# Post-norm transformer layer with banded attention and a ternary-weight feed-forward network

A Trainium2 kernel in raw Bass, and a series of changes to it. Each change is traced through the code, then its result is given.

The kernel works through 16 batch rows in a software pipeline: `steps` runs two lead-in steps and a few unrolled ones around a `Fori` loop, and each step handles four quads of four heads, with scores of one row beside projections of the next and the feed-forward part of the previous. sp moves data, and its `stack` DMAs place the high and low parts of queries and keys in 48 rows of half c of `SQ` and `SK[c]`, while the `nmt` DMAs put the negated row maxima into rows 124 to 127 of `SQ`. pe weaves `scores` and `max_scores` matmuls between the side work, act does the exponentials and copies, dve the maxima, differences and statistics, and pool the masks and part of the layer norms. Counting semaphores order all of it: `s_stf` and `s_mxf` rise by 12 a quad, `s_stk[v]` by 96 a row, and `s_const` counts the instructions that set up the constants.

## The inputs

The reference program's inputs, by name, type and shape:

~~~text
L0_attn_x: float32 [16, 512, 256]
L0_attn_Wqkv: float32 [256, 768]
L0_attn_bqkv: float32 [768]
L0_attn_Wout: float32 [256, 256]
L0_attn_bout: float32 [256]
L0_ffn_W1: float32 [1024, 256]
L0_ffn_b1: float32 [1024]
L0_ffn_W2: float32 [256, 1024]
L0_ffn_b2: float32 [256]
~~~

## The kernel

This version passes the check below. Parts that the changes do not touch are left out, as marked.

~~~python
from contextlib import ExitStack
import concourse.bass as bass
from concourse import mybir
F32 = mybir.dt.float32
F32R = mybir.dt.float32r
ALU = mybir.AluOpType
ACT = mybir.ActivationFunctionType
P = 128
B, S, D = 16, 512, 256
H, DH, W = 16, 16, 128
FF = 1024
NB = S // W
KC = D // P
FC = FF // P
QUADS = H // 4
TB = S // P
EPS = 1e-5
SCALE = 1.0 / 16.0
MASKED = -1e30
CONSTANTS = 11
PCOL = {1: (0, 384, 0, 384), 2: (768, 384, 128, 384), 3: (1536, 512, 256, 256), 0: (1792, 512, 0, 256)}
PW = 2560
SIDE = [
    [("qk", 0), "nmt", "pva", "pvb", "ut", ("vp", 0), ("ot", 0), ("ot", 1), ("qk", 1), ("op", 0), ("op", 1)],
    [("ln1", 0), ("ln1", 1), ("ln1", 2), ("vp", 1), "nmt", ("ln1", 3), "pva", "pvb", ("x1", 0), ("x1", 1),
     ("qk", 2), ("x1", 2), ("x1", 3), "ut", ("qk", 3), ("x1t", 0), ("x1t", 1), ("f1", 0, 0)],
    [("f1", 0, 1), "nmt", ("f1", 0, 2), "pva", "pvb", ("f1", 0, 3), "ut", ("f2", 0), ("f1", 1, 0)],
    [("f1", 1, 1), "nmt", ("xs", 0), "xr", ("ln2", 0), ("ln2", 1), ("f1", 1, 2), ("xs", 1), "pva", "pvb",
     ("f1", 1, 3), "ut", ("f2", 1), ("ln2", 2), ("ln2", 3)],
]
COST = {"qk": (3072, 6), "vp": (3072, 12), "op": (3072, 12), "ut": (1024, 4), "ot": (1024, 4), "x1t": (1024, 4),
        "nmt": (256, 1), "f1": (2560, 10), "f2": (8192, 32), "pva": (1300, 1), "pvb": (1300, 1)}
UNITS = 12
BLOCKS = ((1,), (2,), (3, 0))
N_MAX = 3
SCORES_AT = (0.72, 0.88)
MAXIMA_AT = (0.36, 0.88)
LAG = {"ln1": 1, "ln2": 1, "qk": 1, "ot": 1, "x1t": 0, "f1": 0, "op": 1, "ut": 0, "f2": 1}
N_SHARED = 6 - N_MAX
USES_BANK = {"pva", "ut", "qk", "ot", "op", "vp", "x1t", "f1", "f2", "nmt"}
POST = {"ot", "op", "ln1", "x1", "x1t", "f1", "f2", "ln2"}
def name_of(step):
    return step if isinstance(step, str) else step[0]
def banks():
    out, n = {}, 0
    for v in range(QUADS):
        for step in SIDE[v]:
            if name_of(step) in USES_BANK:
                out[(v, step)] = n % N_SHARED
                n += 1
        out[(v, "pvb")] = out[(v, "pva")]
    return out
NEEDS = {"ot": "ut", "op": "ot", "f1": "x1t", "f2": "f1"}
def weave():
    out = []
    for v in range(QUADS):
        total = sum(COST.get(name_of(s), (0, 0))[0] for s in SIDE[v])
        units = [((i + SCORES_AT[0]) / UNITS * total * SCORES_AT[1], "scores", i) for i in range(UNITS)]
        units += [((i + MAXIMA_AT[0]) / UNITS * total * MAXIMA_AT[1], "max", i) for i in range(UNITS)]
        units.sort()
        at, slot = 0, []
        for s in SIDE[v]:
            cost, places = COST.get(name_of(s), (0, 0))
            slot.append([(int((pos - at) / cost * places), kind, i)
                         for pos, kind, i in units if cost and at <= pos < at + cost])
# ... lines 66 to 68 left out
BANK = banks()
WOVEN = weave()
def stages(at):
    if at is None:
        return True, True, True, True
    return 0 <= at < B, 1 <= at <= B, 0 <= at + 1 < B, 0 <= at + 2 < B
def row_of(v, step, at):
    attn, post, nxt, nxt2 = stages(at)
    name = name_of(step)
    if name in POST:
        return (-1, None) if post else None
    if name in ("qk", "vp"):
        return (1, None) if nxt else None
    if name == "xs":
        return (2, None) if nxt2 else None
    if name == "xr":
        return (0, None) if attn else None
    if name == "nmt":
        if v < 3:
            return (0, v + 1) if attn else None
        return (1, 0) if nxt else None
    if v == 0:
        return (-1, 3) if post else None
    return (0, v - 1) if attn else None
def max_quad(v, at):
    attn, _, nxt, _ = stages(at)
    if v < 2:
        return (0, v + 2) if attn else None
    return (1, v - 2) if nxt else None
def dve_order(v):
    out, late, maxima = [], [], 0
    def due(now):
        while late and late[0][0] <= now:
            out.append(("side", late.pop(0)[1]))
    for step, woven in zip(SIDE[v], WOVEN[v]):
        while late and (any(name_of(s) == NEEDS.get(name_of(step)) for _, s in late)
                        or name_of(step) in USES_BANK and len(late) >= N_SHARED):
            out.append(("side", late.pop(0)[1]))
        for _, kind, i in woven:
# ... lines 108 to 116 left out
def steps(eng, step):
    for at in (-2, -1, 0, 1):
        step(at, at)
    with eng.Fori(2, B - 2) as b:
        step(b, None)
    for at in (B - 2, B - 1, B):
        step(at, at)
def in_register(eng, count):
    if isinstance(count, int):
        return count
    reg = eng.alloc_register()
    eng.reg_mov(reg, count)
    return eng.snap(reg)
def postln_layer(nc, xT, x, wqkv, bqk, bv, wout, bout, w1T, b1, w2T, b2, out):
    ctx = ExitStack()
    with ctx:
        def sb(name, shape, dt=F32):
            return ctx.enter_context(nc.sbuf_tensor(name, shape, dt))
        def sem(name):
            return ctx.enter_context(nc.semaphore(name))
        WQKV = [sb("wqkv_hi", [P, KC, 3 * D], F32R), sb("wqkv_lo", [P, KC, 3 * D], F32R)]
        WOUT = [sb("wout_hi", [P, KC, D], F32R), sb("wout_lo", [P, KC, D], F32R)]
# ... lines 139 to 142 left out
        BQK = sb("bqk", [P, 4])
        BV = sb("bv_cols", [P, KC])
        BOUT = sb("bout_rep", [P, D])
        B2 = sb("b2_rep", [P, D])
        IDN = sb("identity", [P, P])
        ONES = ONES2[:, :].bitcast(F32)
        BAND = sb("band", [P, 3 * W])
        XRAW = sb("x_raw", [P, KC, S])
        XT = [sb("xT_hi", [P, KC, S], F32R), sb("xT_lo", [P, KC, S], F32R)]
        QK = [[sb(f"qk{j}_hi", [P, S], F32R), sb(f"qk{j}_lo", [P, S], F32R)] for j in range(4)]
        SQ = sb("q_stack", [P, 8, S], F32R)
        SK = [sb("k_stack_top", [P, 8, S], F32R), sb("k_stack_bottom", [P, 8, S], F32R)]
        VN = sb("v_next", [P, TB, D])
        VAUG = sb("v_aug", [P, QUADS, TB, 4, 32])
        PR = sb("probs", [P, 2, 2, PW])
        U = sb("u", [P, S])
        RC = sb("recip", [P, TB * 4])
        ON = sb("o_norm", [P, TB, D])
        OT = [sb("oT_x1T_hi", [P, KC, S], F32R), sb("oT_x1T_lo", [P, KC, S], F32R)]
        X1T = OT
        Y = sb("y", [P, TB, D])
        X1 = sb("x1", [P, TB, D])
        HID = [sb("hid_hi", [P, FC, S // 2], F32R), sb("hid_lo", [P, FC, S // 2], F32R)]
        RMAX = sb("rmax", [P, 4, NB])
        NMW = sb("neg_max", [P, 72])
        NM = NMW[:, 0:8 * NB].rearrange("p (a g n) -> p a g n", a=2, g=4)
        NMT = sb("neg_maxT", [8 * NB, W], F32R)
        ST = sb("ln_stats", [P, TB, 6])
        MV1 = sb("ln1_mv", [P, TB, 2])
        MV2 = sb("ln2_mv", [P, TB, 2])
        VE = sb("var_eps", [P, TB])
        HALF = sb("minus_half", [P, TB])
# ... lines 175 to 178 left out
        SUMS = sb("abs_sums_thresholds", [P, 8])
        ABS, THR = SUMS[:, 0:3], SUMS[:, 4:8]
        def bank(name):
            return ctx.enter_context(nc.psum_tensor(name, [P, 512], F32))
        PST = [bank("st_a"), bank("st_b")]
        PMX = [bank(f"mx{i}") for i in range(N_MAX)]
        PG = [bank(f"shared{n}") for n in range(N_SHARED)]
        FLAT = "p c n -> p (c n)"
        PRF = PR[:, 1].rearrange("p g w -> p (g w)")
        HALF_W = KC * FF // 2
        WQRAW = PRF[:, 0:KC * 3 * D].rearrange("p (c n) -> p c n", c=KC)
        WORAW = PRF[:, KC * 3 * D:KC * 4 * D].rearrange("p (c n) -> p c n", c=KC)
# ... lines 191 to 194 left out
        QTMP = X1T[0][:, :, :].rearrange(FLAT)
        QUANTISED = [(1, 0), (1, 1), (0, 1), (0, 0)]
# ... lines 197 to 200 left out
        s_ones = sem("ones_in_k_stack")
        s_const = sem("constants")
        s_blank = sem("blank_constants")
        s_dconst = sem("threshold_steps")
# ... lines 205 to 207 left out
        s_abs = sem("abs_sums_done")
        s_gam = sem("abs_totals_full")
        s_thr = sem("thresholds_done")
        s_wsplit_h = sem("weights_hi")
# ... lines 212 to 221 left out
        s_va = sem("v_aug_done")
        s_stk = [sem(f"stack_in{v}") for v in range(4)]
        s_mxf = sem("max_scores_full")
        s_mxr = sem("max_read")
        s_nmh = sem("neg_max_hi")
        s_nm = sem("neg_max_done")
        s_nmtf = sem("neg_maxT_full")
        s_nmt = sem("neg_maxT_done")
        s_nmin = [sem(f"neg_max_in{v}") for v in range(4)]
        s_stf = sem("scores_full")
        s_exp = sem("exp_done")
        s_mask = sem("mask_done")
# ... lines 234 to 237 left out
        s_on = sem("o_norm_done")
        s_otf = sem("oT_full")
        s_oth = sem("oT_hi_done")
        s_otl = sem("oT_lo_done")
        s_xr = sem("x_residual_in")
        s_xrb = sem("x_residual_biased")
        s_opf = sem("out_proj_full")
        s_y = sem("y_done")
        s_st1 = sem("ln1_stats_done")
        s_mv1 = sem("ln1_mv_done")
        s_ve = sem("var_eps_done")
        s_rs1 = sem("ln1_rstd_done")
        s_nmr = sem("neg_mean_rstd")
        s_x1 = sem("x1_done")
        s_x1tf = sem("x1T_full")
        s_x1h = sem("x1T_hi_done")
        s_x1l = sem("x1T_lo_done")
        s_x1b = sem("x1_biased")
        s_f1f = sem("ffn1_full")
        s_hh = sem("hidden_hi_done")
        s_hl = sem("hidden_lo_done")
        s_f2f = sem("ffn2_full")
        s_z = sem("z_done")
        s_st2 = sem("ln2_stats_done")
        s_mv2 = sem("ln2_mv_done")
        s_rs2 = sem("ln2_rstd_done")
        s_o = sem("out_done")
        s_od = sem("out_stored")
        block = ctx.enter_context(nc.Block())
        @block.sync
        def _(sp):
            sp.dma_start(WQRAW, wqkv.rearrange("(c p) n -> p c n", p=P)).then_inc(s_wq, 16)
            sp.dma_start(BQK[:, :], bqk).then_inc(s_small, 16)
            sp.dma_start(BV[:, :], bv).then_inc(s_small, 16)
            def more_weights():
                for k in range(2):
                    sp.dma_start(W1RAW[k], w1T[P * k:P * k + P]).then_inc(s_w1, 16)
                w2_place = PRF[:, W2AT:W2AT + 2 * HALF_W].rearrange("p (c n) -> p c n", c=FC)
                sp.dma_start(w2_place, w2T.rearrange("(c p) n -> p c n", p=P)).then_inc(s_w2, 16)
                sp.dma_start(WORAW, wout.rearrange("(c p) n -> p c n", p=P)).then_inc(s_wo, 16)
                sp.dma_start(B1R, b1[None, :]).then_inc(s_wo, 16)
                sp.dma_start(BOUT[:, :], bout[None, :].to_broadcast([P, D])).then_inc(s_b2, 16)
                sp.dma_start(B2[:, :], b2[None, :].to_broadcast([P, D])).then_inc(s_b2, 16)
            def stack(r, v, first):
                c, ih = v // 2, v % 2
                scores_read = in_register(sp, 12 * (4 * r - 4 + v) + 12)
                max_read = in_register(sp, 12 * (4 * r + v - 2) + 12)
                sp.wait_ge(s_const, CONSTANTS)
                sp.wait_ge(s_qkh, 4 * r + 2 * c + 2)
                sp.wait_ge(s_qkl, 4 * r + 2 * c + 2)
                if first and v == 0:
                    sp.wait_ge(s_ones, 32)
                if not first:
                    sp.wait_ge(s_stf, scores_read)
                if not (first and v < 2):
                    sp.wait_ge(s_mxf, max_read)
                half = slice(64 * ih, 64 * ih + 64)
                heads = slice(4 * ih, 4 * ih + 4)
                for dst, j, terms in ((SQ, 2 * c, (0, 1, 0)), (SK[c], 2 * c + 1, (0, 0, 1))):
                    for t, part in enumerate(terms):
                        rows = slice(64 * c + 16 * t, 64 * c + 16 * t + 16)
                        sp.dma_start(dst[rows, heads, :].bitcast(F32), QK[j][part][half, :].bitcast(F32)).then_inc(s_stk[v], 16)
            def step(b, at):
                attn, post, nxt, nxt2 = stages(at)
                if nxt2:
                    if at != -2:
                        sp.wait_ge(s_xl, b + 2)
                    sp.dma_start(XRAW[:, :, :], xT[bass.ds(b + 2, 1)].rearrange("a (c p) t -> p (a c) t", p=P)) \
                        .then_inc(s_x, 16)
                if at == -2:
                    more_weights()
                    sp.wait_ge(s_const, CONSTANTS)
                    for c in range(2):
                        sp.dma_start(SK[c][124 + 2 * c:126 + 2 * c, :, :].bitcast(F32), SQ[0:2, :, :].bitcast(F32)) \
                            .then_inc(s_ones, 16)
                if at == 0:
                    sp.wait_ge(s_wsplit_l, 3)
                    sp.dma_start(B1[1:2, :].bitcast(F32), Y[0:1, :, :].rearrange("p t d -> p (t d)")) \
                        .then_inc(s_b1, 16)
                for v in range(QUADS):
                    if v == 0 and attn:
                        stack(b, 3, at == 0)
                    if v > 0 and nxt:
                        stack(b + 1, v - 1, at == -1)
                    if v == 3 and post:
                        store(b, 0)
                    if v == 2 and attn:
                        if at == 0:
                            sp.wait_ge(s_b1, 16)
                        else:
                            sp.wait_ge(s_x1, 4 * b)
                        sp.dma_start(Y[:, :, :], x[bass.ds(b, 1)].rearrange("a (t p) d -> p (a t) d", p=P)) \
                            .then_inc(s_xr, 16)
                    q = row_of(v, "nmt", at)
                    if q is not None:
                        r, vq = b + q[0], q[1]
                        scores_read = in_register(sp, 12 * (4 * r + vq - 1))
                        sp.wait_ge(s_const, CONSTANTS)
                        sp.wait_ge(s_nmt, 4 * r + vq + 1)
                        if at is None or 4 * (at + q[0]) + vq > 1:
                            sp.wait_ge(s_stf, scores_read)
                        c, ih = vq // 2, vq % 2
                        rows = SQ[124 + 2 * c:126 + 2 * c, 4 * ih:4 * ih + 4, :].bitcast(F32)
                        sp.dma_start(rows.rearrange("a g (n q) -> a (g n) q", n=NB), NMT[:, :].bitcast(F32)).then_inc(s_nmin[vq], 16)
                if post:
                    store(b, 1)
            def store(b, hf):
                sp.wait_ge(s_o, 4 * (b - 1) + 2 * hf + 2)
                sp.dma_start(out[bass.ds(b - 1, 1), 256 * hf:256 * hf + 256].rearrange("a (t p) d -> p (a t) d", p=P),
                             X1[:, 2 * hf:2 * hf + 2, :]).then_inc(s_od, 16)
            steps(sp, step)
            sp.wait_ge(s_od, 32 * B)
        @block.tensor
        def _(pe):
            pe.wait_ge(s_const, CONSTANTS)
            pe.wait_ge(s_wsplit_h, 1)
            pe.wait_ge(s_wsplit_l, 1)
            def weight_totals():
                pe.wait_ge(s_abs, 3)
                pe.matmul(PMX[0][:, 0:2], ONES, ABS[:, 0:2], start=True, stop=False)
                pe.matmul(PMX[0][:, 0:1], ONES, ABS[:, 2:3], start=False, stop=True).then_inc(s_gam, 1)
                pe.wait_ge(s_thr, 1)
            reader = [None] * N_SHARED
            def bank_free(n, b):
                if reader[n] is not None:
                    s, per_row, count, dr = reader[n]
                    pe.wait_ge(s, per_row * (b + dr) + count)
                return PG[n]
            def scores(b, v, i, at):
                g, u = i // 3, i % 3
                c, hd = v // 2, 4 * (v % 2) + g
                if i == 0:
                    pe.wait_ge(s_stk[v], 96 * b + 96)
                    pe.wait_ge(s_nmin[v], 16 * b + 16)
                    if v < 2 or stages(at)[2]:
                        pe.wait_ge(s_stk[(v + 2) % 4], 96 * (b + v // 2) + 96)
                if not (at == 0 and v == 0 and i < 2):
                    pe.wait_ge(s_exp, 12 * (4 * b + v) + i - 1)
                for m in BLOCKS[u]:
                    _, _, q0, n = PCOL[m]
                    col = n * (m == 0)
                    mm = pe.matmul(PST[i % 2][:, col:col + n], SK[c][:, hd, W * m:W * m + W],
                                   SQ[:, hd, q0:q0 + n], start=True, stop=True)
                mm.then_inc(s_stf, 1)
            def max_scores(r, v, i, first):
                g, u = i // 3, i % 3
                c, hd = v // 2, 4 * (v % 2) + g
                rows = slice(0, 112)
                if i == 0:
                    pe.wait_ge(s_stk[v], 96 * r + 96)
                if not (first and v == 0 and i < N_MAX):
                    pe.wait_ge(s_mxr, 12 * (4 * r + v) + i - N_MAX + 1)
                for m in BLOCKS[u]:
                    _, _, k0, n = PCOL[m]
                    col = n * (m == 0)
                    mm = pe.matmul(PMX[i % N_MAX][:, col:col + n], SQ[rows, hd, W * m:W * m + W],
                                   SK[c][rows, hd, k0:k0 + n], start=True, stop=True)
                mm.then_inc(s_mxf, 1)
            def split3(ps, lhs, rhs, passed):
                terms = [(a, z, kc) for kc in range(KC) for a, z in ((0, 0), (1, 0), (0, 1))]
                for n, (a, z, kc) in enumerate(terms):
                    passed()
                    mm = pe.matmul(ps, lhs(a, kc), rhs(z, kc), start=(n == 0), stop=(n == len(terms) - 1))
                return mm
            def side_work(v, step, b, dr, vq, at, passed):
                name = name_of(step)
                r = b + dr
                first = at is not None and at + dr == 0
                G, n = None, BANK.get((v, step))
                if n is not None:
                    G = PG[n] if name == "pvb" else bank_free(n, b)
                if name == "pva" or name == "pvb":
                    q = 4 * r + vq
                    if name == "pva":
                        pe.wait_ge(s_mask, 2 * q + 2)
                        pe.wait_ge(s_va, q + 1)
                    for m in ((0, 1) if name == "pva" else (2, 3)):
                        col, pitch, q0, width = PCOL[m]
                        for g in range(4):
                            lo = col + pitch * (g % 2)
                            mm = pe.matmul(G[32 * g:32 * g + 32, q0:q0 + width], VAUG[:, vq, m, g, :],
                                           PR[:, vq % 2, g // 2, lo:lo + width], start=(m == 0), stop=(m == 3),
                                           skip_group_check=True)
                    if name == "pvb":
                        mm.then_inc(s_pvf, 1)
                        reader[n] = (s_u, 4, vq + 1, dr)
                elif name == "ut":
                    pe.wait_ge(s_u, 4 * r + vq + 1)
                    for t in range(TB):
                        passed()
                        mm = pe.transpose(G[:, P * t:P * t + P], U[:, P * t:P * t + P], IDN[:, :])
                    mm.then_inc(s_utf, 1)
                    reader[n] = (s_on, 4, vq + 1, dr)
                elif name == "nmt":
                    pe.wait_ge(s_nm, 4 * r + vq + 1)
                    pe.transpose(G[0:72, 0:W], NMW[:, :], IDN[:, :]) \
                        .then_inc(s_nmtf, 1)
                    reader[n] = (s_nmt, 4, vq + 1, dr)
                elif name == "qk":
                    j = step[1]
                    if j == 0:
                        pe.wait_ge(s_xh, 2 * r + 2)
                        pe.wait_ge(s_xl, r + 1)
                    cols = slice(P * j, P * j + P)
                    split3(G[:, :], lambda a, kc: WQKV[a][:, kc, cols], lambda z, kc: XT[z][:, kc, :], passed) \
                        .then_inc(s_qkf, 1)
# ... lines 444 to 481 left out
                elif name == "f1":
# ... lines 483 to 489 left out
                    for k, f in enumerate((2 * p, 2 * p + 1)):
                        ps = G[:, 256 * k:256 * k + 256]
                        passed()
                        pe.matmul(ps.rearrange("p (a t) -> p a t", a=2), B1[:, P * f:P * f + P],
                                  ONES2[:, None, :].to_broadcast([P, 2, P]), start=True, stop=False)
                        for kc in range(KC):
                            for a in range(2):
                                passed()
                                mm = pe.matmul(ps, W1Q[:, kc, P * f:P * f + P],
                                               X1T[a][:, kc, 256 * hf:256 * hf + 256],
                                               start=False, stop=(kc == KC - 1 and a == 1))
                    mm.then_inc(s_f1f, 1)
                    reader[n] = (s_hl, 8, 4 * hf + p + 1, dr)
# ... lines 503 to 515 left out
            def step(b, at):
                attn = stages(at)[0]
                entry = list(reader)
                for v in range(QUADS):
# ... lines 520 to 524 left out
                        def units(until):
                            for place, kind, i in woven:
                                if places[0] <= place < until:
                                    if kind == "scores" and attn:
                                        scores(b, v, i, at)
                                    elif kind == "max" and q is not None:
                                        max_scores(b + q[0], q[1], i, at == -1)
                            places[0] = until
                        def passed():
                            units(places[0] + 1)
# ... lines 535 to 538 left out
                for n in range(N_SHARED):
                    if reader[n] is not None:
                        reader[n] = reader[n][:3] + (reader[n][3] - 1,)
                assert at is not None or reader == entry
            steps(pe, step)
        @block.scalar
        def _(act):
            act.wait_ge(s_wq, 16)
            act.activation(WQKV[0][:, :, :], WQRAW, ACT.Identity).then_inc(s_wsplit_h, 1)
            def weight_sums(i):
                if i == 0:
                    act.wait_ge(s_w1, 32)
                    for k in range(2):
                        act.activation(W1Q[:, k, :], W1RAW[k], ACT.Abs, accum_out=ABS[:, 2 * k:2 * k + 1]) \
                            .then_inc(s_abs, 1)
                else:
                    act.wait_ge(s_w2, 16)
                    raw = PRF[:, W2AT:W2AT + 2 * HALF_W]
                    act.activation(W2Q[:, :, :].rearrange(FLAT), raw, ACT.Abs, accum_out=ABS[:, 1:2]).then_inc(s_abs, 1)
            def other_weights():
                act.wait_ge(s_wo, 32)
                act.wait_ge(s_const, CONSTANTS)
                act.activation(WOUT[0][:, :, :], WORAW, ACT.Identity).then_inc(s_wsplit_h, 1)
                act.activation(B1[0:1, :], B1R, ACT.Identity).then_inc(s_wsplit_h, 1)
            def exp(b, v, i, at):
# ... lines 564 to 571 left out
                lo = first + n * (g % 2)
                act.wait_ge(s_stf, 12 * q + i + 1)
                act.activation(PR[:, v % 2, g // 2, lo:lo + n], PST[i % 2][:, 0:n], ACT.Exp, scale=SCALE) \
                    .then_inc(s_exp, 1)
            def side_work(v, step, b, dr, vq, at):
# ... lines 577 to 580 left out
                G = PG[n] if n is not None else None
# ... lines 582 to 588 left out
                elif name == "qk":
# ... lines 590 to 593 left out
                    if not first:
                        act.wait_ge(s_stk[2 * (j // 2)], 96 * r)
                        act.wait_ge(s_stk[2 * (j // 2) + 1], 96 * r)
                    act.activation(QK[j][0][:, :], G[:, :], ACT.Identity, bias=BQK[:, j:j + 1]) \
                        .then_inc(s_qkh, 1)
# ... lines 599 to 605 left out
                elif name == "nmt":
                    q = 4 * r + vq
                    act.wait_ge(s_nmtf, q + 1)
                    if not (first and vq == 0):
                        act.wait_ge(s_nmin[(vq + 3) % 4], 16 * r + (0 if vq == 0 else 16))
                    act.activation(NMT[:, :], G[0:8 * NB, 0:W], ACT.Identity).then_inc(s_nmt, 1)
                elif name == "pvb":
                    q = 4 * r + vq
                    act.wait_ge(s_pvf, q + 1)
                    if not (first and vq == 0):
                        act.wait_ge(s_utf, q)
                    act.activation(U[:, :], G[:, :], ACT.Identity).then_inc(s_u, 1)
# ... lines 618 to 644 left out
            def step(b, at):
                attn = stages(at)[0]
                for v in range(QUADS):
                    if at == -1 and v == 0:
# ... lines 649 to 661 left out
        def _(dve):
            dve.memset(VAUG[:, :, :, :, :], 1.0).then_inc(s_const, 1)
            dve.memset(NMW[:, :], 0.0).then_inc(s_const, 1)
            dve.memset(SQ[:, :, :].bitcast(F32), 1.0).then_inc(s_const, 1)
            dve.wait_ge(s_wsplit_h, 1)
            dve.tensor_tensor(WQKV[1][:, :, :], WQRAW, WQKV[0][:, :, :].bitcast(F32), ALU.subtract) \
                .then_inc(s_wsplit_l, 1)
            def other_weights():
                dve.wait_ge(s_wsplit_h, 3)
                dve.tensor_tensor(WOUT[1][:, :, :], WORAW, WOUT[0][:, :, :].bitcast(F32), ALU.subtract) \
                    .then_inc(s_wsplit_l, 1)
                dve.tensor_tensor(Y[0:1, :, :].rearrange("p t d -> p (t d)"), B1R, B1[0:1, :].bitcast(F32),
                                  ALU.subtract).then_inc(s_wsplit_l, 1)
            def thresholds():
                dve.wait_ge(s_gam, 1)
                dve.tensor_scalar(THR[:, 0:2], PMX[0][:, 0:2], 1.0 / (D * FF), EPS, ALU.mult, ALU.add) \
                    .then_inc(s_dconst, 1)
                dve.wait_ge(s_dconst, 1)
                dve.tensor_scalar(THR[:, 2:4], THR[:, 0:2], -0.5, None, ALU.mult).then_inc(s_dconst, 1)
                dve.wait_ge(s_dconst, 2)
                dve.tensor_scalar(THR[:, 0:2], THR[:, 0:2], 0.5, None, ALU.mult).then_inc(s_thr, 1)
            def quantise(n):
                i, k = QUANTISED[n]
                raw = (W1RAW, W2RAW)[i][k]
                ternary = (W1Q, W2Q)[i][:, :, :].rearrange(FLAT)[:, HALF_W * k:HALF_W * (k + 1)]
                dve.wait_ge(s_thr, 1)
                if n > 0:
                    dve.wait_ge(s_quant, n)
                dve.tensor_scalar(QTMP, raw, THR[:, 2 + i:3 + i], None, ALU.is_lt).then_inc(s_dconst, 1)
                dve.wait_ge(s_dconst, 3 + n)
                dve.scalar_tensor_tensor(ternary, raw, THR[:, i:i + 1], QTMP.bitcast(F32), ALU.is_gt,
                                         ALU.subtract).then_inc(s_quant, 1)
            def row_max(r, v, i, first):
                g, u = i // 3, i % 3
                if i == 0 and not (first and v == 0):
                    count = in_register(dve, 4 * r + v)
                    dve.wait_ge(s_const, CONSTANTS)
                    dve.wait_ge(s_nm, count)
                count = in_register(dve, 12 * (4 * r + v) + i + 1)
                dve.wait_ge(s_const, CONSTANTS)
                dve.wait_ge(s_mxf, count)
                for m in BLOCKS[u]:
                    n = PCOL[m][3]
                    ps = PMX[i % N_MAX][:, n * (m == 0):n * (m == 0) + n]
                    band = BAND[:, W:3 * W] if m == 0 else BAND[:, 0:n]
                    mx = dve.tensor_tensor_reduce(ps, ps, band, 1.0, -3e38, ALU.add, ALU.max, RMAX[:, g, m:m + 1])
                mx.then_inc(s_mxr, 1)
            def neg_max(r, v, first):
                q = 4 * r + v
                dve.wait_ge(s_mxr, 12 * q + 12)
                if not (first and v == 0):
                    dve.wait_ge(s_nmtf, q)
                dve.tensor_scalar(NM[:, 0].bitcast(F32R), RMAX[:, :, :], -1.0, None, ALU.mult) \
                    .then_inc(s_nmh, 1)
                dve.wait_ge(s_nmh, q + 1)
                dve.scalar_tensor_tensor(NM[:, 1], RMAX[:, :, :], -1.0, NM[:, 0], ALU.mult,
                                         ALU.subtract).then_inc(s_nm, 1)
            def side_work(v, step, b, dr, vq, at):
# ... lines 720 to 723 left out
                G = PG[n] if n is not None else None
# ... lines 725 to 734 left out
                elif name == "ut":
                    q = 4 * r + vq
                    dve.wait_ge(s_utf, q + 1)
                    if not (first and vq == 0):
                        dve.wait_ge(s_on, q)
                    sums = G[:, :].rearrange("p (a e) -> p a e", e=32)
                    dve.reciprocal(RC[:, :], sums[:, :, 16]).then_inc(s_rc, 1)
                    dve.wait_ge(s_rc, q + 1)
                    if vq == 0 and not first:
                        dve.wait_ge(s_otf, 2 * r)
                    dve.tensor_tensor(ON[:, :, 64 * vq:64 * vq + 64].rearrange("p t (g d) -> p t g d", g=4),
                                      sums[:, :, 0:16].rearrange("p (t g) d -> p t g d", t=TB),
                                      RC[:, :].rearrange("p (t g) -> p t g", t=TB)[:, :, :, None]
# ... lines 748 to 761 left out
                elif name == "ln1":
# ... lines 763 to 768 left out
                    for t in {0: (), 3: (2, 3)}.get(t, (t - 1,)):
                        count = in_register(dve, 4 * r + 1 + t)
                        dve.wait_ge(s_const, CONSTANTS)
                        dve.wait_ge(s_st1, count)
                        dve.bn_aggr(MV1[:, t, :], ST[:, t, :]).then_inc(s_mv1, 1)
# ... lines 774 to 798 left out
                elif name == "ln2":
# ... lines 800 to 805 left out
                    for t in ((t - 1, t) if t % 2 else ()):
                        count = in_register(dve, 4 * r + 1 + t)
                        dve.wait_ge(s_const, CONSTANTS)
                        dve.wait_ge(s_st2, count)
                        dve.bn_aggr(MV2[:, t, :], ST[:, t, :]).then_inc(s_mv2, 1)
# ... lines 811 to 837 left out
        def _(pool):
# ... lines 839 to 841 left out
            pool.affine_select(out=IDN[:, :], in_=IDN[:, :], compare_op=ALU.not_equal, fill=1.0, base=0,
                               pattern=[[-1, P]], channel_multiplier=1).then_inc(s_const, 1)
            pool.affine_select(out=BAND[:, 0:W], in_=BAND[:, 0:W], compare_op=ALU.is_ge, fill=MASKED, base=0,
                               pattern=[[1, W]], channel_multiplier=-1).then_inc(s_const, 1)
            pool.affine_select(out=BAND[:, 2 * W:3 * W], in_=BAND[:, 2 * W:3 * W], compare_op=ALU.is_ge,
                               fill=MASKED, base=0, pattern=[[-1, W]], channel_multiplier=1) \
                .then_inc(s_const, 1)
            pool.memset(HALF[:, :], -0.5).then_inc(s_const, 1)
            pool.memset(ONES2[:, :].bitcast(F32), 1.0).then_inc(s_const, 1)
            pool.memset(B1[:, :].bitcast(F32), 0.0).then_inc(s_const, 1)
            for half in SK:
                pool.memset(half[:, :, :].bitcast(F32), 0.0).then_inc(s_const, 1)
            pool.wait_ge(s_const, CONSTANTS)
            def mask(b, v, g):
                count = in_register(pool, 3 * (16 * b + 4 * v + g) + 3)
                pool.wait_ge(s_const, CONSTANTS)
                pool.wait_ge(s_exp, count)
                pr = PR[:, v % 2, g // 2, :]
# ... lines 860 to 868 left out
            def v_in_place(r, v, first):
                count = in_register(pool, 4 * (r - 1) + v + 1)
                made = in_register(pool, 2 * r + 2)
                pool.wait_ge(s_const, CONSTANTS)
                pool.wait_ge(s_v, made)
                if not first:
                    pool.wait_ge(s_pvf, count)
                pool.tensor_copy(VAUG[:, v, :, :, 0:DH],
                                 VN[:, :, 64 * v:64 * v + 64].rearrange("p t (g d) -> p t g d", g=4)) \
                    .then_inc(s_va, 1)
            def side_work(v, step, b, dr, vq, at):
                name = name_of(step)
                r = b + dr
# ... lines 882 to 892 left out
                elif step == ("ln1", 3):
                    count = in_register(pool, 4 * r + 4)
                    pool.wait_ge(s_const, CONSTANTS)
                    pool.wait_ge(s_mv1, count)
                    pool.tensor_scalar(VE[:, :], MV1[:, :, 1], 1.0, EPS, ALU.mult, ALU.add).then_inc(s_ve, 1)
# ... lines 898 to 907 left out
                elif name == "ln2" and step[1] % 2 == 1:
                    hf = step[1] // 2
                    two = slice(2 * hf, 2 * hf + 2)
                    count = in_register(pool, 4 * r + 2 * hf + 2)
                    pool.wait_ge(s_const, CONSTANTS)
                    pool.wait_ge(s_mv2, count)
                    pool.tensor_scalar(VE[:, two], MV2[:, two, 1], 1.0, EPS, ALU.mult, ALU.add).then_inc(s_ve, 1)
                    pool.wait_ge(s_ve, 3 * r + 2 + hf)
                    pool.tensor_tensor(RS2[:, two], VE[:, two], HALF[:, two], ALU.pow).then_inc(s_rs2, 1)
                    if at == B:
                        return
                    count = in_register(pool, 2 * r + hf + 1)
                    pool.wait_ge(s_const, CONSTANTS)
                    pool.wait_ge(s_rs2, count)
                    for t in (2 * hf, 2 * hf + 1):
                        pool.tensor_scalar(X1[:, t, :], X1[:, t, :], MV2[:, t, 0:1], RS2[:, t:t + 1],
                                           ALU.subtract, ALU.mult).then_inc(s_o, 1)
            def step(b, at):
                attn = stages(at)[0]
                for v in range(QUADS):
                    if v == 0 and attn:
# ... lines 929 to 941 left out
def kernel(L0_attn_x, L0_attn_Wqkv, L0_attn_bqkv, L0_attn_Wout, L0_attn_bout, L0_ffn_W1, L0_ffn_b1,
# ... lines 943 to 964 left out
    aps = {n: nc.dram_tensor(f"in_{n}", a.shape, mybir.dt.from_np(a.dtype), kind="ExternalInput").ap()
           for n, a in arrays.items()}
    out = nc.dram_tensor("out", (B, S, D), F32, kind="ExternalOutput").ap()
# ... lines 968 to 971 left out
~~~

## The check

Each version is built for the chip and then run in the instruction-level simulator with its race detector on. The run must end, and the outputs must be finite and agree with the reference within bounds. A version can fail by a data race (a PSUM bank conflict among them), a semaphore race, a deadlock, NaN or inf, wrong values, a read of memory that it has not written, or a refusal by the build. The simulator fills memory that was never written with NaN and refuses most reads of bytes that still belong to an earlier tile.

## Change 1, to the kernel above

~~~diff
--- before.py
+++ after.py
@@ -280,17 +280,14 @@
                 sp.dma_start(B2[:, :], b2[None, :].to_broadcast([P, D])).then_inc(s_b2, 16)
             def stack(r, v, first):
                 c, ih = v // 2, v % 2
-                scores_read = in_register(sp, 12 * (4 * r - 4 + v) + 12)
-                max_read = in_register(sp, 12 * (4 * r + v - 2) + 12)
-                sp.wait_ge(s_const, CONSTANTS)
                 sp.wait_ge(s_qkh, 4 * r + 2 * c + 2)
                 sp.wait_ge(s_qkl, 4 * r + 2 * c + 2)
                 if first and v == 0:
                     sp.wait_ge(s_ones, 32)
                 if not first:
-                    sp.wait_ge(s_stf, scores_read)
+                    sp.wait_ge(s_stf, 12 * (4 * r - 4 + v) + 12)
                 if not (first and v < 2):
-                    sp.wait_ge(s_mxf, max_read)
+                    sp.wait_ge(s_mxf, 12 * (4 * r + v - 2) + 12)
                 half = slice(64 * ih, 64 * ih + 64)
                 heads = slice(4 * ih, 4 * ih + 4)
                 for dst, j, terms in ((SQ, 2 * c, (0, 1, 0)), (SK[c], 2 * c + 1, (0, 0, 1))):
@@ -331,11 +328,9 @@
                     q = row_of(v, "nmt", at)
                     if q is not None:
                         r, vq = b + q[0], q[1]
-                        scores_read = in_register(sp, 12 * (4 * r + vq - 1))
-                        sp.wait_ge(s_const, CONSTANTS)
                         sp.wait_ge(s_nmt, 4 * r + vq + 1)
                         if at is None or 4 * (at + q[0]) + vq > 1:
-                            sp.wait_ge(s_stf, scores_read)
+                            sp.wait_ge(s_stf, 12 * (4 * r + vq - 1))
                         c, ih = vq // 2, vq % 2
                         rows = SQ[124 + 2 * c:126 + 2 * c, 4 * ih:4 * ih + 4, :].bitcast(F32)
                         sp.dma_start(rows.rearrange("a g (n q) -> a (g n) q", n=NB), NMT[:, :].bitcast(F32)).then_inc(s_nmin[vq], 16)
~~~

In `stack` and the `nmt` branch of sp's `step`, the change drops the `in_register` counts and the `s_const` waits and passes the counts straight to `wait_ge`. Two things are to be checked: whether the direct expressions give the `s_stf` and `s_mxf` waits the same counts inside `Fori`, and whether an earlier `s_const` wait on sp precedes every DMA into `SQ` and `SK`.

`in_register` returns an integer count unchanged, so the unrolled steps wait for the numbers they had. Inside `Fori` it only copies the expression into a register and snaps it, while `sp.wait_ge(s_qkh, 4 * r + 2 * c + 2)` already hands an expression of `r` straight to `wait_ge`. For r = 6 and v = 0 both forms give 12 * 20 + 12 = 252 for `s_stf` and 12 * 22 + 12 = 276 for `s_mxf`.

Three dve memsets and eight pool instructions raise `s_const` to 11, and sp waits for all 11 at `at == -2`, before its `s_ones` DMAs. Of `stages(-2)` only the last entry is true, so neither `stack` nor the `nmt` branch runs in that step. The first `stack` call comes at `at == -1` with v = 1. The Trainium skill, "DMA: Bandwidth & Descriptors", states that a semaphore wait takes place on the issuing sequencer before dispatch. Every DMA into `SQ` or `SK` is therefore dispatched after all the memsets have completed.

Verdict: it passes the check.

Result: the version passed the check.

## Change 2, to the kernel above

~~~diff
--- before.py
+++ after.py
@@ -354,8 +354,8 @@
             pe.wait_ge(s_wsplit_l, 1)
             def weight_totals():
                 pe.wait_ge(s_abs, 3)
-                pe.matmul(PMX[0][:, 0:2], ONES, ABS[:, 0:2], start=True, stop=False)
-                pe.matmul(PMX[0][:, 0:1], ONES, ABS[:, 2:3], start=False, stop=True).then_inc(s_gam, 1)
+                pe.matmul(PMX[0][:, 0:2], ONES[:, :], ABS[:, 0:2], start=True, stop=False)
+                pe.matmul(PMX[0][:, 0:1], ONES[:, :], ABS[:, 2:3], start=False, stop=True).then_inc(s_gam, 1)
                 pe.wait_ge(s_thr, 1)
             reader = [None] * N_SHARED
             def bank_free(n, b):
@@ -366,11 +366,10 @@
             def scores(b, v, i, at):
                 g, u = i // 3, i % 3
                 c, hd = v // 2, 4 * (v % 2) + g
+                rows = slice(64 * c, 64 * c + 50)
                 if i == 0:
                     pe.wait_ge(s_stk[v], 96 * b + 96)
                     pe.wait_ge(s_nmin[v], 16 * b + 16)
-                    if v < 2 or stages(at)[2]:
-                        pe.wait_ge(s_stk[(v + 2) % 4], 96 * (b + v // 2) + 96)
                 if not (at == 0 and v == 0 and i < 2):
                     pe.wait_ge(s_exp, 12 * (4 * b + v) + i - 1)
                 for m in BLOCKS[u]:
~~~

The change writes `ONES[:, :]` in `weight_totals`, defines `rows` in `scores`, and removes the wait there on `s_stk[(v + 2) % 4]`. Two things are to be checked: whether `ONES[:, :]` names the same operand as `ONES`, and whether all partitions of `SQ` that the `scores` matmuls read are ordered against the DMAs of `stack` by the remaining waits.

`ONES` is `ONES2[:, :].bitcast(F32)`, a two-dimensional access pattern, and `[:, :]` takes both dimensions whole. `weight_totals` reads the same bytes.

The matmuls of `scores` do not use `rows`; `SQ[:, hd, q0:q0 + n]` spans all 128 partitions. Quads v and (v + 2) % 4 stack rows 0 to 47 and 64 to 111 of the same heads, so quad v reads its partner's rows too. `max_quad` names that partner, in row b for v < 2 and b + 1 otherwise, and `max_scores` at i = 0 waits for its `s_stk` at 96 * r + 96: the semaphore and count of the removed line. `weave` sorts maximum 0, at 0.36 / 12, ahead of score 0, at 0.72 / 12, so pe meets that wait first. In the last row at v >= 2 `max_quad` gives None, and the old condition was false.

The next `stack` into these rows is quad v of row b + 1, held until all 12 scores here count in `s_stf`. Rows 124 to 127 are held likewise: the `nmt` DMA of quad q waits for 12 * (q - 1).

Verdict: it passes the check.

Result: the version passed the check.

## Change 3, on top of change 1

~~~diff
--- before.py
+++ after.py
@@ -17,7 +17,7 @@
 EPS = 1e-5
 SCALE = 1.0 / 16.0
 MASKED = -1e30
-CONSTANTS = 11
+CONSTANTS = 10
 PCOL = {1: (0, 384, 0, 384), 2: (768, 384, 128, 384), 3: (1536, 512, 256, 256), 0: (1792, 512, 0, 256)}
 PW = 2560
 SIDE = [
~~~

The change lowers `CONSTANTS` from 11 to 10 in the version whose `stack` and `nmt` branch no longer wait on `s_const`. Two things are to be checked: whether sp's remaining `s_const` wait at `at == -2` puts the memsets of `SQ` and `SK` before sp's DMAs on them, and whether pe's opening `s_const` wait covers every constant that its matmuls and transposes read.

In the version it starts from, `stack` and the `nmt` branch rely on sp's wait at `at == -2`. Three dve memsets, the third of `SQ`, and eight pool instructions, the last two the memsets of `SK[0]` and `SK[1]`, raise `s_const` by 11 in all. A wait for ten passes after three from dve and seven from pool, with `SK[1]` still being zeroed while the DMA for `c == 1` writes ones into `SK[1][126:128]`. It passes equally after two from dve and eight from pool, with the memset of `SQ` open while both DMAs read `SQ[0:2, :, :]`. The count does not tell the two cases apart, so neither memset is ordered before these DMAs.

pe's opening `pe.wait_ge(s_const, CONSTANTS)` counts to the same ten and is ambiguous in the same way. `scores` and `max_scores` read `SQ` and `SK` only after `s_stk[v]` has reached 96, and sp issues those `stack` DMAs from `at == -1` on, after the `s_ones` DMAs. sp's wait is therefore where the order is lost first.

Verdict: it fails with a semaphore race.

Result: the version failed with a semaphore race.

~~~text
SemaphoreRace: SP (I-64) waits for semaphore $105 constants >= 10, which can be met by DVE (I-5057) (incremented it to 1), DVE (I-5058) (incremented it to 2), DVE (I-5059) (incremented it to 3), Pool (I-7072) (incremented it to 4), Pool (I-7075) (incremented it to 5), Pool (I-7078) (incremented it to 6), Pool (I-7081) (incremented it to 7), Pool (I-7082) (incremented it to 8), Pool (I-7083) (incremented it to 9), Pool (I-7084) (incremented it to 10) and also by DVE (I-5057) (incremented it to 1), DVE (I-5058) (incremented it to 2), Pool (I-7072) (incremented it to 4), Pool (I-7075) (incremented it to 5), Pool (I-7078) (incremented it to 6), Pool (I-7081) (incremented it to 7), Pool (I-7082) (incremented it to 8), Pool (I-7083) (incremented it to 9), Pool (I-7084) (incremented it to 10), Pool (I-7085) (incremented it to 11): on hardware the wait may pass after either.
~~~

## Change 4, to the kernel above

~~~diff
--- before.py
+++ after.py
@@ -331,11 +331,9 @@
                     q = row_of(v, "nmt", at)
                     if q is not None:
                         r, vq = b + q[0], q[1]
-                        scores_read = in_register(sp, 12 * (4 * r + vq - 1))
-                        sp.wait_ge(s_const, CONSTANTS)
                         sp.wait_ge(s_nmt, 4 * r + vq + 1)
                         if at is None or 4 * (at + q[0]) + vq > 1:
-                            sp.wait_ge(s_stf, scores_read)
+                            sp.wait_ge(s_stf, 12 * (4 * r + vq - 1))
                         c, ih = vq // 2, vq % 2
                         rows = SQ[124 + 2 * c:126 + 2 * c, 4 * ih:4 * ih + 4, :].bitcast(F32)
                         sp.dma_start(rows.rearrange("a g (n q) -> a (g n) q", n=NB), NMT[:, :].bitcast(F32)).then_inc(s_nmin[vq], 16)
~~~

In the `nmt` branch of sp's `step`, the change drops the `scores_read` register and the `s_const` wait and passes the count straight to the `s_stf` wait. Two things are to be checked: whether that expression gives the wait the same count for a loop-variable `b`, and whether the `SQ` memset is ordered before the DMA from `NMT` without the removed wait.

With an integer `b`, `in_register` hands the count back as it is. In `Fori` it moves `12 * (4 * r + vq - 1)` into a register, and the wait above the changed one, `sp.wait_ge(s_nmt, 4 * r + vq + 1)`, already gives `wait_ge` an expression of the same variables. At b = 2 the four passes through the branch wait for 96, 108, 120 and 132 in either form. `scores` adds 12 a quad, so for q = 4 * r + vq the count covers quad q - 2, which reads the same four heads of `SQ`.

The memset of `SQ` is one of the 11 increments of `s_const`, and sp waits for all 11 at `at == -2`. There `row_of` returns None for `nmt` at every v, since `attn` and `nxt` are both false. The first DMA from `NMT` belongs to `at == -1`, v = 3. By the Trainium skill, "DMA: Bandwidth & Descriptors", the issuing sequencer finishes a wait before it dispatches, so the ones are in `SQ` before rows 124 to 127 are replaced.

Verdict: it passes the check.

Result: the version passed the check.
